# A change to a kernel

A Trainium2 kernel in raw Bass. Each change is traced through the code before it is run; then its result is given, and at the end why.

## The inputs

From the reference program:

~~~python
kernel_name = 'mk_conv_seq_d2_conv_nchw512_r4_d43c47'
~~~

The reference program's inputs, by name, type and shape:

~~~text
x: float32 [2, 128, 56, 56]
L0_conv_w_qs: float32 [128, 128]
L0_conv_b_qs: float32 [128]
L0_conv_w_vs: float32 [128, 128]
L0_conv_b_vs: float32 [128]
L0_conv_mix_w: float32 [2, 16]
L0_conv_w_out: float32 [128, 128]
L0_conv_bn_gamma: float32 [128]
L0_conv_bn_beta: float32 [128]
L1_conv_gamma: float32 [1, 128, 1, 1]
L1_conv_w_qkv: float32 [384, 128]
L1_conv_w_out: float32 [128, 128]
L1_conv_cpb_w0: float32 [32, 2]
L1_conv_cpb_b0: float32 [32]
L1_conv_cpb_w1: float32 [32, 32]
L1_conv_cpb_b1: float32 [32]
L1_conv_cpb_w2: float32 [8, 32]
L1_conv_cpb_b2: float32 [8]
~~~

## The kernel

This version passes the check below. Parts that the changes do not touch are left out, as marked.

~~~python
import numpy as np
import concourse.bass as bass
from concourse import mybir
from contextlib import ExitStack
F32, F16, BF16 = mybir.dt.float32, mybir.dt.float16, mybir.dt.bfloat16
ALU, ACT, AX = mybir.AluOpType, mybir.ActivationFunctionType, mybir.AxisListType
NB, C, H, W = 2, 128, 56, 56
N = H * W
HP = H // 2
NP = HP * HP
QB = 8 * W
ROWS8 = H // 8
QT = 2 * W
TILES = QB // QT
QT0 = 128
HD = 16
D = 2 * H - 1
DR = D + 1
TROWS = 4
TC = TROWS * D
ROUNDS = DR // (4 * TROWS)
BROWS = H + 7
MROWS = H + 6
SPLIT = 31
HALF = NP // 2
INV_BN = float(np.float32(1.0) / np.sqrt(np.float32(1.0 + 1e-5)))
LN_EPS = 1e-5
MAXROW = 48
QW, KW, VW, OW, BV, BQ, BK, WG = 0, 256, 512, 576, 704, 768, 770, 772
C_ID, C_SEL, C_FLIP, C_ONE, C_QM, C_KM, C_MEAN, C_EPS, CW = 0, 128, 132, 188, 189, 191, 193, 321, 322
S_W0Y, S_W0X, S_W1, S_W2, S_B0, S_B1, S_B2, S_WQ, S_BQ, S_GBN, S_BETA, S_GLN, SW = (
    0, 128, 256, 384, 512, 513, 514, 515, 643, 644, 645, 646, 647)
B_SUM, B_MEAN, B_LOG, B_TOP, B_EXP, B_DEN, B_GBN, BW = 0, 2, 4, 20, 28, 44, 52, 53
A_Q, A_K, AW = 0, 2, 4
NET = [(step - depth, depth) for step in range(ROUNDS + 2) for depth in (2, 1, 0) if 0 <= step - depth < ROUNDS]
NET_HIDDEN = [layer for layer in NET if layer[1] < 2]
RING, RING0, PV = 3, 4, 7
PRE, POST = 14, 14
GROUPS0, GROUPS1 = 4, 2
FIRST1 = NB * GROUPS0 * ROWS8
class Unit:
    def __init__(self, i):
        self.i = i
        self.biased = i >= FIRST1
        groups = GROUPS1 if self.biased else GROUPS0
        k = i - FIRST1 if self.biased else i
        self.group = i // ROWS8
        self.b, self.g, self.u = k // (groups * ROWS8), k // ROWS8 % groups, k % ROWS8
        self.tiles = 28 if self.biased else 7
        self.keys = 128 if self.biased else QT
        if self.biased:
            self.work = [(p, t, c) for p in range(2) for t in range(TILES) for c in range(7)]
            return
        self.wide = 3 + (self.u + 1) % 2
        self.tile0 = QT0 // 2 * (self.u % 2)
        self.slot = 2 * ((4 * self.group + self.u // 2) % 2) + self.u % 2
        self.work = [(t, c) for t in range(self.wide) for c in range(2)]
    def queries(self, t):
        return QT0 // 2 if self.u == ROWS8 - 1 and t == 3 else QT0
UNITS = [Unit(i) for i in range(FIRST1 + NB * GROUPS1 * ROWS8)]
BASE = [0]
for unit in UNITS:
    BASE.append(BASE[-1] + unit.tiles)
STEPS = [(unit, kt) for unit in UNITS for kt in range(unit.tiles)]
LAST = len(STEPS)
HALVES = (2, 3, 0, 1)
class Plan:
    def __init__(self):
        self.pairs = {(s, w): [] for s in range(-PRE, LAST + POST) for w in "ab"}
        self.jobs = {(s, w): [] for s in range(-PRE, LAST + POST) for w in "ab"}
        self.deal_pairs()
        self.place_jobs()
        self.number()
    def start(self, i):
        return BASE[i] if i >= 0 else -7
    def window(self, unit):
        first, end = self.start(unit.i - 1) - 1, BASE[unit.i] - 1
        if not unit.biased and 0 < unit.u < ROWS8 - 1:
            return (first, end - 1) if unit.u % 2 else (first - 1, end)
        return first - (not unit.biased and unit.u > 0), end
    def deal_pairs(self):
        for unit in UNITS:
            places = [(s, w) for s in range(*self.window(unit)) for w in ("ab" if unit.biased else "a")]
            for k, what in enumerate(unit.work):
                self.pairs[places[k * len(places) // len(unit.work)]].append((unit, k, what))
    def place_jobs(self):
        def put(s, w, *job):
            self.jobs[s, w if 0 <= s < LAST and STEPS[s][0].biased else "b"].append(job)
        for n in range(2):
            put(-13 + n, "b", "k", 0, n, 0)
        put(-11, "b", "v", 0, 0)
        for unit in UNITS:
            i = unit.i
            at = self.start(i - 1) - (4 if unit.biased else 6) + (i == 0)
            for p in range(2 if unit.biased else 1):
                put(at, "b", "q", i, p)
            if unit.biased:
                put(BASE[i] - 10 if i > FIRST1 else BASE[i] - 1, "a", "s", i, 0)
                put(BASE[i] - 1, "a", "s", i, 1)
            else:
                put(BASE[i] - 1, "b", "s", i, 0)
            put(BASE[i + 1] + (10 if i >= FIRST1 else 9), "b", "o", i)
        for n in range(len(NET)):
            put(n, "b", "n", n)
        put(2, "b", "x", 0)
        put(4, "b", "x", 1)
        for group in range(1, len(UNITS) // ROWS8):
            first = UNITS[group * ROWS8]
            if not first.biased:
                at = BASE[first.i - 3]
                put(at, "b", "k", group, 0, 0)
                put(at + 2, "b", "k", group, 1, 0)
                put(at + 4, "b", "v", group, 0)
                continue
            before = range(BASE[first.i - 4], BASE[first.i - 2] + UNITS[first.i - 2].tiles - 3)
            todo = [("k", group, n, p) for n in range(7) for p in range(2)] + [("v", group, m) for m in range(4)]
            for k, job in enumerate(todo):
                put(before[k * len(before) // len(todo)], "b", *job)
        for b in range(NB):
            first = FIRST1 + b * GROUPS1 * ROWS8
            steps = range(BASE[first - 6], BASE[first - 4])
            for n in range(7):
                at = steps[2 * n * len(steps) // 14]
                put(at, "b", "m", b, n)
                put(at + 1, "b", "w", b, n)
    def number(self):
        self.ring, self.nth = {}, {}
        self.order, count = [], {}
        for s in range(-PRE, LAST + POST):
            for w in "ab":
                for unit, k, what in self.pairs[s, w]:
                    for r in range(2 if unit.biased else 4):
                        self.add(("c", unit.i, k, r), count)
                for job in self.jobs[s, w]:
                    self.add(job, count)
    def add(self, job, count):
        self.ring[job] = len(self.order)
        kind = "stack" if job[0] in "qk" else job[0]
        self.nth[job] = count.get(kind, 0)
        count[kind] = self.nth[job] + 1
        self.order.append(job)
    def last(self, kind, match):
        return max(self.nth[j] + 1 for j in self.order if j[0] in kind and match(j))
PLAN = Plan()
def bank_of(job):
    return RING0 + PLAN.ring[job] % RING
def build(nc, x, small, mixes, consts, wg0, wg1, out):
    ctx = ExitStack()
    with ctx:
        def sb(name, shape, dt=F32):
            return ctx.enter_context(nc.sbuf_tensor(name, shape, dt))
        def sem(name):
            return ctx.enter_context(nc.semaphore(name))
# ... lines 154 to 163 left out
        keys = [sb(f"keys{k}", [128, 2, 28 * 128], F16) for k in range(2)]
# ... lines 165 to 167 left out
        projected = sb("projected", [128, 2, QB])
# ... lines 169 to 172 left out
        maxes0 = sb("maxes0", [QT0, 2, 4, 4, 2])
        maxes1 = sb("maxes1", [QT, 2, TILES, 2, 7])
        negmax0 = sb("negmax0", [QT0, 2, 4, 128], F16)
        negmax1 = sb("negmax1", [QT, 2, TILES, 128], F16)
        sums = [sb(f"sums{k}", [128, QB]) for k in range(2)]
        den = sb("den", [QT, 4, TILES])
        rden = sb("rden", [QT, 4, TILES])
        rwide = sb("rwide", [128, QB])
        flip = sb("flip", [QT, W], F16)
        lnt = sb("lnt", [128, 2, QB])
        bstage = sb("bstage", [128, 4, BROWS * W], F16)
        mstage = sb("mstage", [128, 2, 2, MROWS * W], BF16)
        P = ctx.enter_context(nc.psum_tensor("P", [128, 8, 512], F32))
        early = mstage[:, :, :, :].rearrange("p a s n -> p (a s n)").bitcast(F32)
        pooled = [early[:, 0:NP], early[:, 4100:4100 + NP]]
        mix = early[:, 800:800 + 1024]
        pos = early[:, 1824:1824 + 5 * DR].rearrange("p (a n) -> p a n", n=DR)
        tall = early[:, 2400:2400 + H * HP].rearrange("p (y x) -> p y x", x=HP)
        posq = early[:, 4000:4000 + 4 * ROUNDS]
        narrow = [early[:, 5000 + 256 * k:5256 + 256 * k].rearrange("p (a s j) -> p a s j", a=2, j=32) for k in range(2)]
        flat = bstage[:, :, :].rearrange("p s n -> p (s n)")
        tab_hi, tab_lo = flat[:, 0:ROUNDS * TC], flat[:, ROUNDS * TC:2 * ROUNDS * TC]
        tab_bf = flat[:, 2 * ROUNDS * TC:3 * ROUNDS * TC].bitcast(BF16)
        lots = flat[:, 3 * ROUNDS * TC:3 * ROUNDS * TC + 10 * 448].bitcast(F32).rearrange("p (a n) -> p a n", n=448)
        keys0 = [keys[1][:, 0, k * NP:(k + 1) * NP] for k in range(2)]
        vals0 = [vals[1][:, 7 * k:7 * k + 7, :, :] for k in range(2)]
        t_hi = nc.dram_tensor("t_hi", (8, DR * D), F16)
        t_lo = nc.dram_tensor("t_lo", (8, DR * D), F16)
        t_bf = nc.dram_tensor("t_bf", (8, DR * D), BF16)
        g_bias = nc.dram_tensor("g_bias", (8, QT, D * W), F16)
        g_max = nc.dram_tensor("g_max", (8, QT, (D - 1) * W), BF16)
        d_den = nc.dram_tensor("d_den", (4, QB), F32)
        d_rden = nc.dram_tensor("d_rden", (4, QB), F32)
        small_loaded, mix_loaded, x_loaded = sem("small_loaded"), sem("mix_loaded"), [sem("x_loaded0"), sem("x_loaded1")]
        wg_loaded, wg_ready, wout_ready = [sem("wg_loaded0"), sem("wg_loaded1")], sem("wg_ready"), sem("wout_ready")
        blank, marks_loaded = sem("blank"), sem("marks_loaded")
        cleared, xacc_made = sem("cleared"), sem("xacc_made")
        pool_steps, pooled_made = [sem("pool_steps0"), sem("pool_steps1")], sem("pooled_made")
        pos_made, pos_steps, logs_made = sem("pos_made"), sem("pos_steps"), sem("logs_made")
        net_mm, net_act, net_dve = sem("net_mm"), sem("net_act"), sem("net_dve")
        table_made, table_stored, spread = sem("table_made"), sem("table_stored"), sem("spread")
        sums_of_x, pi_mm, pi_act, pi_dve, pi_made = (
            sem("sums_of_x"), sem("pi_mm"), sem("pi_act"), sem("pi_dve"), sem("pi_made"))
        proj_made, copied, high_made, stacked = (sem(n) for n in ("proj_made", "copied", "high_made", "stacked"))
        vproj, vals_made = sem("vproj"), sem("vals_made")
        ln_mean, ln_cent, ln_sq, ln_var, ln_own, ln_inv, ln_done = (sem(n) for n in (
# ... lines 219 to 221 left out
        st_made, exp_done, pv_done = sem("st_made"), sem("exp_done"), sem("pv_done")
        sums_made, den_out, den_in, rden_made, rden_out, rden_in = (sem(n) for n in (
            "sums_made", "den_out", "den_in", "rden_made", "rden_out", "rden_in"))
        scaled_made, yproj, added = sem("scaled_made"), sem("yproj"), sem("added")
# ... lines 226 to 233 left out
        def key_columns(group, p, n, rows):
            return keys[group % 2][rows, p, n * 512:(n + 1) * 512].rearrange("k (a c) -> k a c", c=64)[:, :, 0:W]
        def stack_source(job):
            if job[0] == "q":
                unit = UNITS[job[1]]
                return src[unit.b][:, unit.u * QB:(unit.u + 1) * QB], job[2], QB
            first = UNITS[job[1] * ROWS8]
            if first.biased:
                return src[first.b][:, job[2] * QB:(job[2] + 1) * QB], job[3], QB
            return pooled[first.b][:, job[2] * HALF:(job[2] + 1) * HALF], 0, HALF
        def group_of(job):
            return UNITS[job[1]].group if job[0] in "qso" else job[1]
        def is_biased(group):
            return group >= NB * GROUPS0
        def loads(group):
            nth = group // 2 + 1
            return 16 * (5 * min(nth, NB * GROUPS0 // 2) + max(0, nth - NB * GROUPS0 // 2))
        def load_group(eng, group):
            k = group % 2
            if is_biased(group):
                eng.dma_start(wg[k][:, :], wg1[(group - NB * GROUPS0) % GROUPS1]).then_inc(wg_loaded[k], 16)
                return
            packed = wg0[group % GROUPS0]
            eng.dma_start(wg[k][:, :], packed).then_inc(wg_loaded[k], 16)
            for s in range(4):
                p, r = s // 2, s % 2
                eng.dma_start(quarter[k][32 * s:32 * s + 24, :], packed[64 * r:64 * r + 24, BQ + p:BK + p + 1])\
                    .then_inc(wg_loaded[k], 16)
        block = ctx.enter_context(nc.Block())
        @block.sync
        def _(sp):
# ... lines 265 to 293 left out
            def stage_max(i, p):
                unit = UNITS[i]
                rows = g_max[4 * unit.g + 2 * p:4 * unit.g + 2 * p + 2, :, unit.u * QB:unit.u * QB + MROWS * W]
                sp.dma_start(mstage[0:QT, p, :, :], rows.rearrange("s p n -> p s n")).then_inc(mbias_in[p], 16)
            def stage_rows(i, lo, hi, arrived):
                unit = UNITS[i]
                rows = g_bias[4 * unit.g:4 * unit.g + 4, :, unit.u * QB + lo * W:unit.u * QB + hi * W]
                sp.dma_start(bstage[0:QT, :, lo * W:hi * W], rows.rearrange("s p n -> p s n")).then_inc(arrived, 16)
# ... lines 302 to 307 left out
            for i in range(FIRST1 - 1, len(UNITS)):
# ... lines 309 to 312 left out
                if i + 2 < len(UNITS):
                    sp.wait_ge(neg_made[0], FIRST1 + k + 2)
                    stage_max(i + 2, 0)
                if i >= FIRST1 and i + 1 < len(UNITS):
# ... lines 317 to 326 left out
            unit = UNITS[-1]
            sp.wait_ge(added, len(UNITS))
            sp.dma_start(out[unit.b][:, unit.u * QB:(unit.u + 1) * QB],
                         xacc[:, unit.b * N + unit.u * QB:unit.b * N + (unit.u + 1) * QB]).then_inc(out_stored, 16)
            sp.wait_ge(out_stored, NB * ROWS8 * 16)
        @block.gpsimd
        def _(pool):
            G = nc.gpsimd
# ... lines 335 to 345 left out
            def scale_weights(group):
                k = group % 2
                pool.wait_ge(wg_loaded[k], loads(group))
                if is_biased(group):
                    qb, kb, n = wg[k][:, BQ:BQ + 2], wg[k][:, BK:BK + 2], 2
                    one = cst[:, C_ONE:C_ONE + 1]
                    G.tensor_scalar(wg[k][:, KW:KW + 256], wg[k][:, KW:KW + 256], HD ** -0.5, None, ALU.mult)
                else:
                    qb, kb, n = quarter[k][:, 0:1], quarter[k][:, 2:3], 1
                    one = marks[:, 3:4]
                    blocks = wg[k][:, QW:QW + 512].rearrange("c (s j) -> c s j", j=64)
                    G.tensor_scalar(narrow[k][:, 0, :, 0:24], blocks[:, 0:4, 0:24], 1.0, None, ALU.mult)
                    G.tensor_scalar(narrow[k][:, 1, :, 0:24], blocks[:, 4:8, 0:24], HD ** -0.5, None, ALU.mult)
                G.tensor_scalar(biases[k][:, A_Q:A_Q + n], qb, 1.0, None, ALU.mult)
                G.tensor_scalar(biases[k][:, A_K:A_K + n], kb, HD ** -0.5, one, ALU.mult, ALU.add).then_inc(wg_ready, 1)
            def weigh_output(group):
                first = UNITS[group * ROWS8]
                k, at = group % 2, 2 * first.g + first.b
                pool.wait_ge(pi_made, 1)
                G.tensor_scalar(wg[k][:, OW:OW + 128], wg[k][:, OW:OW + 128], pi[:, at:at + 1], None, ALU.mult)\
                    .then_inc(wout_ready, 1)
            def normalise(s):
                if s - 1 in BASE[1:]:
                    j = BASE.index(s - 1) - 1
                    pool.wait_ge(sums_made, j + 1)
                    pool.dma_start(d_den[:, :], sums[j % 2][HD:128:32, :]).then_inc(den_out, 16)
                if s - 2 in BASE[1:]:
                    j = BASE.index(s - 2) - 1
                    pool.wait_ge(den_out, 16 * (j + 1))
                    pool.dma_start(den[:, :, :], d_den[:, :].rearrange("s (p a) -> p s a", a=TILES)).then_inc(den_in, 16)
                if s - 5 in BASE[1:]:
                    j = BASE.index(s - 5) - 1
                    pool.wait_ge(rden_made, j + 1)
                    pool.dma_start(d_rden[:, :].rearrange("s (p a) -> p s a", a=TILES), rden[:, :, :]).then_inc(rden_out, 16)
                if s - 6 in BASE[1:]:
                    j = BASE.index(s - 6) - 1
                    pool.wait_ge(rden_out, 16 * (j + 1))
                    if j:
                        pool.wait_ge(yproj, j)
                    pool.dma_start(rwide[:, :], d_rden[:, :].unsqueeze(1).broadcast_to([4, 32, QB])).then_inc(rden_in, 16)
                if s - 8 in BASE[1:]:
                    j = BASE.index(s - 8) - 1
                    pool.wait_ge(rden_in, 16 * (j + 1))
                    G.tensor_tensor(rwide[:, :], sums[j % 2][:, :], rwide[:, :], ALU.mult).then_inc(scaled_made, 1)
            def stack(job):
                _, p, width = stack_source(job)
                group, n = group_of(job), PLAN.nth[job]
                k, c = group % 2, "qk".index(job[0])
                mask = cst[:, (C_QM, C_KM)[c] + 1:(C_QM, C_KM)[c] + 2] if is_biased(group) else marks[:, 2 * c:2 * c + 1]
                f, h = projected[:, n % 2, 0:width], high[:, 0:width]
                pool.wait_ge(copied, n + 1)
                if n:
                    pool.wait_ge(stacked, n)
                G.tensor_scalar(h, f, mask, None, ALU.mult).then_inc(high_made, 1)
                if job[0] == "q":
                    unit = UNITS[job[1]]
                    o = q_stack[:, 2 * (unit.i % 2) + p if unit.biased else unit.slot, :]
                elif is_biased(group):
                    pool.wait_ge(cleared, 3 if k == 0 else 5)
                    o = key_columns(group, p, job[2], slice(0, 128))
                    f, h = (a.rearrange("k (a c) -> k a c", c=W) for a in (f, h))
                else:
                    o = keys0[k][:, job[2] * HALF:(job[2] + 1) * HALF]
                pool.wait_ge(high_made, n + 1)
                G.tensor_tensor(o, f, h, ALU.add).then_inc(stacked, 1)
            def clear_second(k):
                G.memset(keys[k][:, :, :], 0.0)
                G.memset(vals[k][:, :, :, :], 0.0).then_inc(cleared, 1)
                pool.wait_ge(cleared, 2 + 2 * k)
                G.memset(vals[k][0:W, :, :, HD:HD + 1], 1.0)
                G.memset(vals[k][64:64 + W, :, :, HD:HD + 1], 1.0).then_inc(cleared, 1)
                pool.wait_ge(cleared, 3 + 2 * k)
            def pool_source(b):
                img = src[b][:, :].rearrange("c (y x) -> c y x", x=W)
                px = pooled[b].rearrange("c (y x) -> c y x", x=HP)
                own = pool_steps[1]
                pool.wait_ge(x_loaded[b], 16)
                pool.wait_ge(pooled_made, 1)
                G.tensor_tensor(tall, img[:, :, 0::2], img[:, :, 1::2], ALU.add).then_inc(own, 1)
                pool.wait_ge(own, 1)
                G.tensor_tensor(tall[:, :, 1:HP], tall[:, :, 1:HP], img[:, :, 1:W - 2:2], ALU.add).then_inc(own, 1)
                pool.wait_ge(own, 2)
# ... lines 428 to 430 left out
                pool.wait_ge(own, 4)
                G.tensor_scalar(pooled[b], pooled[b], 1.0 / 9.0, None, ALU.mult).then_inc(own, 1)
                pool.wait_ge(own, 5)
                G.tensor_scalar(px[:, 0, :], px[:, 0, :], 1.5, None, ALU.mult).then_inc(own, 1)
                pool.wait_ge(own, 6)
                G.tensor_scalar(px[:, :, 0], px[:, :, 0], 1.5, None, ALU.mult).then_inc(pooled_made, 1)
            pool.wait_ge(small_loaded, 32)
            pool.wait_ge(marks_loaded, 8 * 16)
            scale_weights(0)
            for s in range(-PRE, LAST + POST):
                normalise(s)
                for w in "ab":
                    for job in PLAN.jobs[s - 1, w] if s > -PRE else []:
                        if job[0] in "qk":
                            stack(job)
                if s == -1:
                    scale_weights(1)
                if s == 5:
                    clear_second(0)
                if s == 10:
                    weigh_output(0)
                    weigh_output(1)
                if s == BASE[8]:
                    pool_source(1)
                if s == BASE[FIRST1 + 1] + 9:
                    clear_second(1)
                for group in range(2, len(UNITS) // ROWS8):
                    if s == BASE[(group - 1) * ROWS8 + 1] + 3:
                        pool.wait_ge(yproj, (group - 1) * ROWS8)
                        load_group(pool, group)
                        scale_weights(group)
                        if not is_biased(group):
                            weigh_output(group)
        @block.tensor
        def _(pe):
            mm = nc.tensor.matmul
            def free(job):
                n = PLAN.ring[job] - RING
                if n < 0:
                    return
                last = PLAN.order[n]
                count = PLAN.nth[last] + 1
                if last[0] == "c":
                    pe.wait_ge(max_done, count)
                elif last[0] in "qk":
                    pe.wait_ge(copied, count)
                elif last[0] == "v":
                    pe.wait_ge(vals_made, count)
                elif last[0] == "s":
                    pe.wait_ge(shifted, count)
                elif last[0] == "o":
                    pe.wait_ge(added, count)
                elif last[0] == "n":
                    pe.wait_ge(net_act, count)
                elif last[0] == "m":
                    pe.wait_ge(ln_cent, count)
                elif last[0] == "w":
                    pe.wait_ge(ln_own, count)
                elif last[1] == 0:
# ... lines 490 to 492 left out
            def stacks_ready(unit, k):
                if k == 0:
                    pe.wait_ge(stacked, 1 + max(PLAN.nth["q", unit.i, int(unit.biased)],
                                                PLAN.last("k", lambda j: j[1] == unit.group) - 1))
                elif not unit.biased and unit.u < ROWS8 - 1 and k == 6:
                    pe.wait_ge(stacked, 1 + PLAN.nth["q", unit.i + 1, 0])
            def first_pass0(unit, k, what, r):
                t, c = what
                if r == 0:
                    stacks_ready(unit, k)
                job, h = ("c", unit.i, k, r), HALVES[r]
                free(job)
                rows = slice(32 * h, 32 * h + 24)
                at, size = unit.slot * QB + unit.tile0 + t * QT0, unit.queries(t)
                mm(P[0:size, bank_of(job), 0:HALF], q_flat[rows, at:at + size],
                   keys0[unit.group % 2][rows, c * HALF:(c + 1) * HALF], start=True, stop=True).then_inc(scores_made, 1)
            def first_pass1(unit, k, what):
                p, t, c = what
                stacks_ready(unit, k)
                for r in range(2):
                    job = ("c", unit.i, k, r)
                    free(job)
                    o = P[0:QT, bank_of(job), 0:QB]
                    rows = slice(64 * r, 64 * r + 48)
                    mm(o.rearrange("q (a n) -> q a n", n=W), q_stack[rows, 2 * (unit.i % 2) + p, t * QT:(t + 1) * QT],
                       key_columns(unit.group, p, c, rows), start=True, stop=True).then_inc(scores_made, 1)
# ... lines 519 to 549 left out
            def values(s):
                unit, kt = STEPS[s]
                pe.wait_ge(exp_done, 2 * s + 2)
                if kt == 0:
                    pe.wait_ge(vals_made, PLAN.last("v", lambda j: j[1] == unit.group))
                    if unit.i:
                        pe.wait_ge(sums_made, unit.i)
                kr = unit.keys
                table = vals[unit.group % 2] if unit.biased else vals0[unit.group % 2]
# ... lines 559 to 566 left out
            def project(job):
# ... lines 568 to 577 left out
                if first.biased:
                    pe.wait_ge(ln_done, ROWS8 * (first.b + 1))
                elif job[0] == "k":
                    pe.wait_ge(pooled_made, first.b + 1)
                else:
                    pe.wait_ge(x_loaded[first.b], 16)
                free(job)
                mm(P[:, bank_of(job), 0:width], weights, tokens, start=True, stop=True)\
                    .then_inc(proj_made, 1)
            def project_values(job):
                _, group, m = job
                first = UNITS[group * ROWS8]
                if first.biased:
                    pe.wait_ge(ln_done, ROWS8 * (first.b + 1))
                else:
                    pe.wait_ge(pooled_made, first.b + 1)
                free(job)
                tokens = src[first.b] if first.biased else pooled[first.b]
# ... lines 596 to 602 left out
            def turn_maxima(job):
                _, i, p = job
                unit = UNITS[i]
                pe.wait_ge(neg_made[p], 1 + (i - FIRST1 if p else i))
                free(job)
                bank = bank_of(job)
# ... lines 609 to 624 left out
            def project_out(job):
                _, j = job
                unit = UNITS[j]
                if not unit.biased:
                    pe.wait_ge(wout_ready, unit.group + 1)
                pe.wait_ge(scaled_made, j + 1)
                free(job)
                mm(P[:, bank_of(job), 0:QB], wg[unit.group % 2][:, OW:OW + 128], rwide[:, :], start=True, stop=True)\
                    .then_inc(yproj, 1)
            def network(job):
# ... lines 635 to 637 left out
                if depth:
                    pe.wait_ge(net_dve, NET_HIDDEN.index((r, depth - 1)) + 1)
                    free(job)
                    w = (S_W1, S_W2)[depth - 1]
# ... lines 642 to 665 left out
            def moment(job):
                kind, b, n = job
                if kind == "m":
                    pe.wait_ge(added, GROUPS0 * ROWS8 * (b + 1))
                    free(job)
                    mm(P[:, bank_of(job), 0:QB], mean, xacc[:, b * N + n * QB:b * N + (n + 1) * QB], start=True, stop=True)\
                        .then_inc(ln_mean, 1)
                else:
                    pe.wait_ge(ln_sq, ROWS8 * b + n + 1)
                    free(job)
                    mm(P[:, bank_of(job), 0:QB], mean, lnt[:, 0, :], start=True, stop=True).then_inc(ln_var, 1)
            def beside(s, w):
                for job in PLAN.jobs[s, w]:
                    if job[0] in "qk":
                        project(job)
                    elif job[0] == "v":
                        project_values(job)
                    elif job[0] == "s":
                        turn_maxima(job)
                    elif job[0] == "o":
                        project_out(job)
                    elif job[0] == "n":
                        network(job)
                    elif job[0] == "x":
                        mixture(job)
                    else:
                        moment(job)
# ... lines 693 to 731 left out
        def _(act):
            A = nc.scalar.activation
            act.wait_ge(small_loaded, 32)
            def residual(b):
                act.wait_ge(x_loaded[b], 16)
                A(xacc[:, b * N:(b + 1) * N], src[b][:, :], ACT.Identity, bias=sml[:, S_BETA:S_BETA + 1]).then_inc(xacc_made, 1)
            act.wait_ge(pos_steps, 1)
            A(pos[:, 2, :], pos[:, 1, :], ACT.Ln, bias=1.0).then_inc(logs_made, 1)
            def exponentials(s, p):
                unit, kt = STEPS[s]
                kr = unit.keys
                act.wait_ge(st_made, 2 * s + p + 1)
                if p == 0 and s >= 3:
                    act.wait_ge(pv_done, s - 2)
                A(probs[0:kr, s % 3, 2 * p:2 * p + 2, :], P[0:kr, 2 * p:2 * p + 2, 0:QB], ACT.Exp).then_inc(exp_done, 1)
            def take_projection(job):
                _, p, width = stack_source(job)
                k, n = group_of(job) % 2, PLAN.nth[job]
                at = (A_Q, A_K)["qk".index(job[0])] + p
                act.wait_ge(proj_made, n + 1)
                if n >= 2:
                    act.wait_ge(stacked, n - 1)
                A(projected[:, n % 2, 0:width], P[:, bank_of(job), 0:width], ACT.Identity, bias=biases[k][:, at:at + 1])\
                    .then_inc(copied, 1)
            def shift(job):
                _, i, p = job
                act.wait_ge(neg_turned, PLAN.nth[job] + 1)
                A(q_two[i % 2][:, p, :], P[:, bank_of(job), 0:QB], ACT.Copy).then_inc(shifted, 1)
            def network(job):
                n = job[1]
                r, depth = NET[n]
                act.wait_ge(net_mm, n + 1)
                if r and depth < 2:
                    act.wait_ge(net_dve, NET_HIDDEN.index((r - 1, depth)) + 1)
                elif r:
                    act.wait_ge(table_made, 3 * r)
                b = (S_B0, S_B1, S_B2)[depth]
                A(lots[:, depth, 0:TC], P[:, bank_of(job), 0:TC], ACT.Identity, bias=sml[:, b:b + 1]).then_inc(net_act, 1)
            def mixture(job):
                if job[1] == 0:
                    act.wait_ge(pi_mm, 1)
                    A(bar[:, B_MEAN:B_MEAN + 2], P[:, bank_of(job), 0:2], ACT.Identity, bias=sml[:, S_BQ:S_BQ + 1],
                      scale=1.0 / N).then_inc(pi_act, 1)
                else:
                    act.wait_ge(pi_dve, 4)
                    A(bar[:, B_EXP:B_EXP + 16], bar[:, B_LOG:B_LOG + 16], ACT.Exp).then_inc(pi_act, 1)
            def moment(job):
                kind, b, n = job
                nth = ROWS8 * b + n
                if kind == "m":
                    act.wait_ge(ln_cent, nth + 1)
                    if nth:
                        act.wait_ge(ln_var, nth)
                    A(lnt[:, 0, :], src[b][:, n * QB:(n + 1) * QB], ACT.Square).then_inc(ln_sq, 1)
                else:
                    act.wait_ge(ln_var, nth + 1)
                    if nth:
                        act.wait_ge(ln_done, nth)
                    A(lnt[:, 1, :], P[:, bank_of(job), 0:QB], ACT.Ln, bias=cst[:, C_EPS:C_EPS + 1]).then_inc(ln_own, 1)
                    act.wait_ge(ln_own, nth + 1)
                    A(lnt[:, 1, :], lnt[:, 1, :], ACT.Exp, scale=-0.5).then_inc(ln_inv, 1)
            def beside(s, w):
                for job in PLAN.jobs[s, w]:
                    if job[0] in "qk":
                        take_projection(job)
                    elif job[0] == "s":
                        shift(job)
                    elif job[0] == "n":
                        network(job)
                    elif job[0] == "x":
                        mixture(job)
                    elif job[0] in "mw":
                        moment(job)
            for s in range(-PRE, LAST + POST):
                for p, w in enumerate("ab"):
                    if 0 <= s < LAST:
                        exponentials(s, p)
                    if p == 0 and s - 1 in BASE[1:]:
                        j = BASE.index(s - 1) - 1
                        act.wait_ge(pv_done, s - 1)
                        if j >= 2:
                            act.wait_ge(scaled_made, j - 1)
                        A(sums[j % 2][:, :], P[:, PV, 0:QB], ACT.Copy).then_inc(sums_made, 1)
                    beside(s, w)
                if s in (1, 6):
                    residual(s // 6)
        @block.vector
        def _(dve):
            V = nc.vector
            def pool_source(b):
                img = src[b][:, :].rearrange("c (y x) -> c y x", x=W)
                px = pooled[b].rearrange("c (y x) -> c y x", x=HP)
                own = pool_steps[0]
                dve.wait_ge(x_loaded[b], 16)
                V.tensor_tensor(tall, img[:, :, 0::2], img[:, :, 1::2], ALU.add).then_inc(own, 1)
                dve.wait_ge(own, 1)
                V.tensor_tensor(tall[:, :, 1:HP], tall[:, :, 1:HP], img[:, :, 1:W - 2:2], ALU.add).then_inc(own, 1)
                dve.wait_ge(own, 2)
# ... lines 830 to 832 left out
                dve.wait_ge(own, 4)
                V.tensor_scalar(pooled[b], pooled[b], 1.0 / 9.0, None, ALU.mult).then_inc(own, 1)
                dve.wait_ge(own, 5)
                V.tensor_scalar(px[:, 0, :], px[:, 0, :], 1.5, None, ALU.mult).then_inc(own, 1)
                dve.wait_ge(own, 6)
                V.tensor_scalar(px[:, :, 0], px[:, :, 0], 1.5, None, ALU.mult).then_inc(pooled_made, 1)
            def first_pass0(unit, k, what):
                t, c = what
                size, n = unit.queries(t), unit.wide
                for r in range(4):
# ... lines 843 to 845 left out
                    V.tensor_reduce(out=maxes0[0:size, unit.i % 2, t, HALVES[r], c:c + 1],
                                    in_=P[0:size, bank_of(job), 0:HALF], op=ALU.max, axis=AX.X).then_inc(max_done, 1)
                if k + 1 == len(unit.work):
                    dve.wait_ge(max_done, PLAN.nth["c", unit.i, k, 3] + 1)
                    if unit.i:
                        dve.wait_ge(neg_turned, PLAN.nth["s", unit.i - 1, 0] + 1)
                    V.tensor_reduce(out=negmax0[:, unit.i % 2, 0:n, 24::32], in_=maxes0[:, unit.i % 2, 0:n, :, :],
                                    op=ALU.max, axis=AX.X, negate=True).then_inc(neg_made[0], 1)
            def first_pass1(unit, k, what):
                p, t, c = what
                if (t, c) == (0, 0):
                    dve.wait_ge(mbias_in[p], 16 * (unit.i - FIRST1 + 1))
                for r in range(2):
                    job = ("c", unit.i, k, r)
# ... lines 860 to 873 left out
            def settle(n):
                while waiting and PLAN.ring[waiting[0]] <= n:
                    job = waiting.pop(0)
                    if job[0] == "w":
                        normed(job)
                    elif job[0] == "n":
                        network(job)
                    else:
                        mixture_end()
# ... lines 883 to 898 left out
            def add_up(job):
# ... lines 900 to 908 left out
                else:
                    V.scalar_tensor_tensor(out=acc, in0=y, scalar=bar[:, B_GBN:B_GBN + 1], in1=acc,
                                           op0=ALU.mult, op1=ALU.add).then_inc(added, 1)
            def network(job):
                n = job[1]
                r, depth = NET[n]
                dve.wait_ge(net_act, n + 1)
                if depth < 2:
                    if r:
                        dve.wait_ge(net_mm, NET.index((r - 1, depth + 1)) + 1)
                    V.scalar_tensor_tensor(out=lots[:, 3 + depth, 0:TC], in0=lots[:, depth, 0:TC], scalar=0.1,
                                           in1=lots[:, depth, 0:TC], op0=ALU.mult, op1=ALU.max).then_inc(net_dve, 1)
                    return
                cols = slice(r * TC, (r + 1) * TC)
# ... lines 923 to 927 left out
            def mixture_begin(job):
                dve.wait_ge(pi_mm, 2)
                V.tensor_copy(bar[:, B_LOG:B_LOG + 16], P[:, bank_of(job), 0:16]).then_inc(pi_dve, 1)
                dve.wait_ge(pi_dve, 1)
                V.tensor_tensor(bar[:, B_TOP:B_TOP + 8], bar[:, own], bar[:, partner], ALU.max).then_inc(pi_dve, 1)
                dve.wait_ge(pi_dve, 2)
                V.tensor_tensor(bar[:, own], bar[:, own], bar[:, B_TOP:B_TOP + 8], ALU.subtract).then_inc(pi_dve, 1)
                V.tensor_tensor(bar[:, partner], bar[:, partner], bar[:, B_TOP:B_TOP + 8], ALU.subtract).then_inc(pi_dve, 1)
            def mixture_end():
                dve.wait_ge(pi_act, 2)
                V.tensor_tensor(bar[:, B_DEN:B_DEN + 8], bar[:, B_EXP:B_EXP + 8], bar[:, B_EXP + 8:B_EXP + 16], ALU.add)\
                    .then_inc(pi_dve, 1)
                dve.wait_ge(pi_dve, 5)
                V.reciprocal(bar[:, B_TOP:B_TOP + 8], bar[:, B_DEN:B_DEN + 8]).then_inc(pi_dve, 1)
                dve.wait_ge(pi_dve, 6)
                V.tensor_tensor(pi[:, :], bar[:, B_EXP:B_EXP + 8], bar[:, B_TOP:B_TOP + 8], ALU.mult).then_inc(pi_made, 1)
            def centre(job):
                _, b, n = job
                dve.wait_ge(ln_mean, ROWS8 * b + n + 1)
                V.tensor_tensor(src[b][:, n * QB:(n + 1) * QB], xacc[:, b * N + n * QB:b * N + (n + 1) * QB],
                                P[:, bank_of(job), 0:QB], ALU.subtract).then_inc(ln_cent, 1)
            def normed(job):
                _, b, n = job
                cols = slice(n * QB, (n + 1) * QB)
                dve.wait_ge(ln_inv, ROWS8 * b + n + 1)
                V.scalar_tensor_tensor(out=src[b][:, cols], in0=src[b][:, cols], scalar=sml[:, S_GLN:S_GLN + 1],
                                       in1=lnt[:, 1, :], op0=ALU.mult, op1=ALU.mult).then_inc(ln_done, 1)
            def beside(s, w):
                for job in PLAN.jobs[s, w]:
                    settle(PLAN.ring[job] - RING)
                    if job[0] in "wn":
                        waiting.append(job)
                    elif job[0] == "v":
                        place_values(job)
                    elif job[0] == "o":
                        add_up(job)
                    elif job[0] == "m":
                        centre(job)
                    elif job == ("x", 1):
                        mixture_begin(job)
                        waiting.append(job)
            V.memset(P[:, PV, :], 0.0)
            V.memset(negmax0[:, :, :, :], 0.0)
# ... lines 971 to 977 left out
            V.scalar_tensor_tensor(out=pos[:, 1, :], in0=pos[:, 0, :], scalar=-1.0, in1=pos[:, 0, :],
                                   op0=ALU.mult, op1=ALU.max).then_inc(pos_steps, 1)
            V.tensor_scalar(pos[:, 3, :], pos[:, 0, :], 1.0, -1.0, ALU.min, ALU.max).then_inc(pos_steps, 1)
            for s in range(-PRE, LAST + POST):
                for w in "ab":
                    for group in PLAN.pairs[s, w]:
                        (first_pass1 if group[0].biased else first_pass0)(*group)
                    settle(len(PLAN.order))
                    beside(s, w)
                if s == 0:
                    for b in range(NB):
                        dve.wait_ge(x_loaded[b], 16)
                        V.tensor_reduce(out=bar[:, B_SUM + b:B_SUM + b + 1], in_=src[b][:, :], op=ALU.add, axis=AX.X)\
                            .then_inc(sums_of_x, 1)
                if s == -2:
                    dve.wait_ge(logs_made, 1)
                    dve.wait_ge(pos_steps, 2)
                    V.tensor_tensor(pos[:, 4, :], pos[:, 2, :], pos[:, 3, :], ALU.mult).then_inc(pos_steps, 1)
                    dve.wait_ge(pos_steps, 3)
                    for j in range(4):
                        q = slice(32 * j, 32 * j + 32)
                        last = V.tensor_copy(posq[q, :].rearrange("p (r a) -> p r a", a=TROWS),
                                             pos[q, 4, :].rearrange("p (r b a) -> p r b a", b=4, a=TROWS)[:, :, j, :])
                    last.then_inc(pos_steps, 1)
                for j in (j for j in range(len(UNITS)) if s == BASE[j + 1] + 4):
                    dve.wait_ge(den_in, 16 * (j + 1))
                    V.reciprocal(rden[:, :, :], den[:, :, :]).then_inc(rden_made, 1)
            settle(len(PLAN.order))
def kernel(**inputs):
    import numpy as _np
    import concourse.bacc as _bacc
    from concourse import mybir as _mybir
    from concourse.bass_utils import run_bass_kernel_spmd as _run
    a = {k: _np.asarray(v) for k, v in inputs.items()}
    f = _np.float32
    def pack(wq, bq, wk, bk, wv, bv, wo, groups, heads_of, width, part_of):
        blocks = 48 // width if width == 16 else 4
        w = _np.zeros((groups, 128, WG), f)
        for g in range(groups):
            for s in range(4):
                h, part, p, r = heads_of(g, s), part_of(s), s // 2, s % 2
                rows = slice(h * 16 + part * width, h * 16 + part * width + width)
# ... lines 1020 to 1028 left out
                w[g, :, BV + 16 * s:BV + 16 * s + 16] = bv[head]
        return w
    zero = _np.zeros(128, f)
    wq, bq = a['L0_conv_w_qs'], a['L0_conv_b_qs']
# ... lines 1033 to 1077 left out
    args = [nc.dram_tensor(n, v.shape, _mybir.dt.from_np(v.dtype), kind="ExternalInput").ap() for n, v in arrays.items()]
    args.append(nc.dram_tensor("out_0", (NB, C, N), _mybir.dt.float32, kind="ExternalOutput").ap())
# ... lines 1080 to 1083 left out
~~~

## The check

Each version is built for the chip and then run in the instruction-level simulator with its race detector on. The run must end, and the outputs must be finite and agree with the reference within bounds. A version can fail by a data race, a semaphore race, a deadlock, NaN or inf, wrong values, a read of memory that it has not written, or a refusal by the build. The simulator fills memory that was never written with NaN and refuses most reads of bytes that still belong to an earlier tile.

## Change 1, to the kernel above

~~~diff
--- before.py
+++ after.py
@@ -36,6 +36,7 @@
 NET_HIDDEN = [layer for layer in NET if layer[1] < 2]
 RING, RING0, PV = 3, 4, 7
 PRE, POST = 14, 14
+SLOW, SUMS0 = 38, 8
 GROUPS0, GROUPS1 = 4, 2
 FIRST1 = NB * GROUPS0 * ROWS8
 class Unit:
@@ -64,6 +65,25 @@
 STEPS = [(unit, kt) for unit in UNITS for kt in range(unit.tiles)]
 LAST = len(STEPS)
 HALVES = (2, 3, 0, 1)
+def stages(i):
+    gap = min(6, max(2, SLOW - i)) if i < FIRST1 else 2
+    before = STAGES[-1] if STAGES else {}
+    at = {"copied": BASE[i + 1] + 1}
+    def follow(stage, step, other):
+        at[stage] = max(step, before.get(other, step))
+    follow("stored", at["copied"], "loaded")
+    follow("loaded", at["stored"] + gap, "inverted")
+    follow("inverted", at["loaded"] + gap, "stored_back")
+    follow("stored_back", at["inverted"] + 1, "widened")
+    follow("widened", at["stored_back"] + gap, "projected")
+    at["multiplied"] = at["widened"] + gap
+    at["projected"] = at["multiplied"] + 1
+    return at
+STAGES = []
+for unit in UNITS:
+    STAGES.append(stages(unit.i))
+def at_stage(stage, s):
+    return [i for i, steps in enumerate(STAGES) if steps[stage] == s]
 class Plan:
     def __init__(self):
         self.pairs = {(s, w): [] for s in range(-PRE, LAST + POST) for w in "ab"}
@@ -99,7 +119,7 @@
                 put(BASE[i] - 1, "a", "s", i, 1)
             else:
                 put(BASE[i] - 1, "b", "s", i, 0)
-            put(BASE[i + 1] + (10 if i >= FIRST1 else 9), "b", "o", i)
+            put(STAGES[i]["projected"], "b", "o", i)
         for n in range(len(NET)):
             put(n, "b", "n", n)
         put(2, "b", "x", 0)
@@ -107,7 +127,7 @@
         for group in range(1, len(UNITS) // ROWS8):
             first = UNITS[group * ROWS8]
             if not first.biased:
-                at = BASE[first.i - 3]
+                at = BASE[first.i - 3] + 6
                 put(at, "b", "k", group, 0, 0)
                 put(at + 2, "b", "k", group, 1, 0)
                 put(at + 4, "b", "v", group, 0)
@@ -194,6 +214,9 @@
         tab_hi, tab_lo = flat[:, 0:ROUNDS * TC], flat[:, ROUNDS * TC:2 * ROUNDS * TC]
         tab_bf = flat[:, 2 * ROUNDS * TC:3 * ROUNDS * TC].bitcast(BF16)
         lots = flat[:, 3 * ROUNDS * TC:3 * ROUNDS * TC + 10 * 448].bitcast(F32).rearrange("p (a n) -> p a n", n=448)
+        early_sums = keys[0][:, :, :].rearrange("p a n -> p (a n)").bitcast(F32).rearrange("p (k n) -> p k n", n=QB)
+        def sums_of(j):
+            return early_sums[:, j % SUMS0, :] if j < SLOW else sums[j % 2][:, :]
         keys0 = [keys[1][:, 0, k * NP:(k + 1) * NP] for k in range(2)]
         vals0 = [vals[1][:, 7 * k:7 * k + 7, :, :] for k in range(2)]
         t_hi = nc.dram_tensor("t_hi", (8, DR * D), F16)
@@ -365,28 +388,29 @@
                 G.tensor_scalar(wg[k][:, OW:OW + 128], wg[k][:, OW:OW + 128], pi[:, at:at + 1], None, ALU.mult)\
                     .then_inc(wout_ready, 1)
             def normalise(s):
-                if s - 1 in BASE[1:]:
-                    j = BASE.index(s - 1) - 1
-                    pool.wait_ge(sums_made, j + 1)
-                    pool.dma_start(d_den[:, :], sums[j % 2][HD:128:32, :]).then_inc(den_out, 16)
-                if s - 2 in BASE[1:]:
-                    j = BASE.index(s - 2) - 1
-                    pool.wait_ge(den_out, 16 * (j + 1))
-                    pool.dma_start(den[:, :, :], d_den[:, :].rearrange("s (p a) -> p s a", a=TILES)).then_inc(den_in, 16)
-                if s - 5 in BASE[1:]:
-                    j = BASE.index(s - 5) - 1
-                    pool.wait_ge(rden_made, j + 1)
-                    pool.dma_start(d_rden[:, :].rearrange("s (p a) -> p s a", a=TILES), rden[:, :, :]).then_inc(rden_out, 16)
-                if s - 6 in BASE[1:]:
-                    j = BASE.index(s - 6) - 1
+                for j in at_stage("multiplied", s):
+                    pool.wait_ge(rden_in, 16 * (j + 1))
+                    G.tensor_tensor(rwide[:, :], sums_of(j), rwide[:, :], ALU.mult).then_inc(scaled_made, 1)
+                for j in at_stage("widened", s):
                     pool.wait_ge(rden_out, 16 * (j + 1))
                     if j:
                         pool.wait_ge(yproj, j)
                     pool.dma_start(rwide[:, :], d_rden[:, :].unsqueeze(1).broadcast_to([4, 32, QB])).then_inc(rden_in, 16)
-                if s - 8 in BASE[1:]:
-                    j = BASE.index(s - 8) - 1
-                    pool.wait_ge(rden_in, 16 * (j + 1))
-                    G.tensor_tensor(rwide[:, :], sums[j % 2][:, :], rwide[:, :], ALU.mult).then_inc(scaled_made, 1)
+                for j in at_stage("stored_back", s):
+                    pool.wait_ge(rden_made, j + 1)
+                    if j:
+                        pool.wait_ge(rden_in, 16 * j)
+                    pool.dma_start(d_rden[:, :].rearrange("s (p a) -> p s a", a=TILES), rden[:, :, :]).then_inc(rden_out, 16)
+                for j in at_stage("loaded", s):
+                    pool.wait_ge(den_out, 16 * (j + 1))
+                    if j:
+                        pool.wait_ge(rden_made, j)
+                    pool.dma_start(den[:, :, :], d_den[:, :].rearrange("s (p a) -> p s a", a=TILES)).then_inc(den_in, 16)
+                for j in at_stage("stored", s):
+                    pool.wait_ge(sums_made, j + 1)
+                    if j:
+                        pool.wait_ge(den_in, 16 * j)
+                    pool.dma_start(d_den[:, :], sums_of(j)[HD:128:32, :]).then_inc(den_out, 16)
             def stack(job):
                 _, p, width = stack_source(job)
                 group, n = group_of(job), PLAN.nth[job]
@@ -409,6 +433,8 @@
                 pool.wait_ge(high_made, n + 1)
                 G.tensor_tensor(o, f, h, ALU.add).then_inc(stacked, 1)
             def clear_second(k):
+                if k == 0:
+                    pool.wait_ge(scaled_made, SLOW)
                 G.memset(keys[k][:, :, :], 0.0)
                 G.memset(vals[k][:, :, :, :], 0.0).then_inc(cleared, 1)
                 pool.wait_ge(cleared, 2 + 2 * k)
@@ -445,7 +471,7 @@
                             stack(job)
                 if s == -1:
                     scale_weights(1)
-                if s == 5:
+                if s == STAGES[SLOW - 1]["multiplied"] + 3:
                     clear_second(0)
                 if s == 10:
                     weigh_output(0)
@@ -455,9 +481,11 @@
                 if s == BASE[FIRST1 + 1] + 9:
                     clear_second(1)
                 for group in range(2, len(UNITS) // ROWS8):
-                    if s == BASE[(group - 1) * ROWS8 + 1] + 3:
+                    done = STAGES[(group - 1) * ROWS8 - 1]["projected"]
+                    if s == done + 1:
                         pool.wait_ge(yproj, (group - 1) * ROWS8)
                         load_group(pool, group)
+                    if s == done + 5:
                         scale_weights(group)
                         if not is_biased(group):
                             weigh_output(group)
@@ -806,12 +834,13 @@
                 for p, w in enumerate("ab"):
                     if 0 <= s < LAST:
                         exponentials(s, p)
-                    if p == 0 and s - 1 in BASE[1:]:
-                        j = BASE.index(s - 1) - 1
+                    for j in at_stage("copied", s) if p == 0 else []:
                         act.wait_ge(pv_done, s - 1)
-                        if j >= 2:
+                        if SUMS0 <= j < SLOW:
+                            act.wait_ge(scaled_made, j - SUMS0 + 1)
+                        elif j >= SLOW + 2:
                             act.wait_ge(scaled_made, j - 1)
-                        A(sums[j % 2][:, :], P[:, PV, 0:QB], ACT.Copy).then_inc(sums_made, 1)
+                        A(sums_of(j), P[:, PV, 0:QB], ACT.Copy).then_inc(sums_made, 1)
                     beside(s, w)
                 if s in (1, 6):
                     residual(s // 6)
@@ -999,8 +1028,10 @@
                         last = V.tensor_copy(posq[q, :].rearrange("p (r a) -> p r a", a=TROWS),
                                              pos[q, 4, :].rearrange("p (r b a) -> p r b a", b=4, a=TROWS)[:, :, j, :])
                     last.then_inc(pos_steps, 1)
-                for j in (j for j in range(len(UNITS)) if s == BASE[j + 1] + 4):
+                for j in at_stage("inverted", s):
                     dve.wait_ge(den_in, 16 * (j + 1))
+                    if j:
+                        dve.wait_ge(rden_out, 16 * j)
                     V.reciprocal(rden[:, :, :], den[:, :, :]).then_inc(rden_made, 1)
             settle(len(PLAN.order))
 def kernel(**inputs):
~~~

### Trace

1. The diff, in order.
 - Constants `SLOW, SUMS0 = 38, 8`.
 - `stages(i)`, `STAGES`, `at_stage`: a step table per unit.
 - `"o"` jobs move to `STAGES[i]["projected"]`.
 - Unbiased k/v jobs for groups 1 to 7 move 6 steps later.
 - `early_sums`: eight F32 slices over `keys[0]`; `sums_of(j)` uses them for j < 38.
 - `normalise` is reordered, with added waits on `rden_in`, `rden_made`, `den_in`.
 - `clear_second(0)` waits `scaled_made` 38 and moves from step 5.
 - Group load and scaling move to `done + 1` and `done + 5`.
 - ACT's copy into `sums_of(j)` has new waits.
 - DVE's reciprocal moves to `inverted`, with a wait on `rden_out`.

2. The table. FIRST1 = 56, 84 units, BASE[i] = 7i up to 56, then 28 apart.
 - Unit 0 (gap 6): copied and stored 8, loaded 14, inverted 20, stored_back 21, widened 27, multiplied 33, projected 34.
 - Unit 1: 15, 21, 27, 28, 34, 40, 41. From there the period is 7: projected = 34 + 7j, up to unit 32 (258).
 - Unit 33 (gap 5): stored 239, loaded 244, inverted 249, stored_back 251, widened 258, multiplied 263, projected 264.
 - Unit 34: 246, 250, 254, 258, 264, 268, 269. Unit 35: 253, 256, 259, 264, 269, 272, 273.
 - Unit 36: 260, 262, 264, 269, 273, 275, 276. Unit 37: 267, 269, 271, 273, 276, 278, 279.
 - Unit 83: projected is BASE[84] + 11 = LAST + 11, inside `LAST + POST` = LAST + 14.
 - The loops reach every stage, and every `put` key exists.

3. Does `early_sums` fit? `keys[0]` is 2·3584 = 7168 F16 per partition, which is 3584 F32 = 8·448, exact. The slices start at multiples of 1792 bytes, so F32 alignment holds relative to the tensor. `[HD:128:32, :]` on the view gives partitions 16, 48, 80, 112, stepped through dim 0, as the Trainium skill's SBUF page requires for an SBUF operand. ACT writes an SBUF destination and GpSimd reads SBUF only; both are legal.

4. Who else uses `keys[0]` before the clear? `keys0` lives in `keys[1]`, `vals0` in `vals[1]`. `key_columns` is called for biased groups only; even groups 8 and 10 use `keys[0]`. Group 8 k jobs start at BASE[52] = 364. `clear_second(0)` now runs at 278 + 3 = 281, and `stack` still has `pool.wait_ge(cleared, 3 ...)`. The second clear comes at BASE[57] + 9 = 429, so the `cleared` counts 2, 3, 4, 5 keep their order. Omitted lines might touch `keys[0]`; nothing printed does.

5. Can the memset overtake a reader? The last slice readers are the store of unit 37 and its multiply. `pool.wait_ge(scaled_made, SLOW)` gives 38, i.e. units 0 to 37 multiplied; the pool waited `den_out` for unit 37 at `loaded`. ACT's writes precede `sums_made`, which the pool waited on. Closed by those lines.

6. Reuse of the slices. For j = 8 ACT waits `scaled_made` 1 (unit 0); for j = 37, 30 (unit 29, the same slot 5). j = 38 and 39 take fresh `sums[0]` and `sums[1]` without a wait; j = 40 waits 39, which is unit 38 finished. A scaled unit's denominator store has also landed, since the pool's chain waits `den_out`, `rden_out`, `rden_in`. Steps: unit 0 multiplied at 33, unit 8 copied at 64. No race and no stall.

7. Shared single buffers now overlap across units, so each needs its own guard.
 - `d_den`: store j waits `den_in` 16j.
 - `den`: load j waits `rden_made` j.
 - `rden`: DVE waits `rden_out` 16j.
 - `d_rden`: stored_back waits `rden_in` 16j.
 - `rwide`: widening waits `yproj` j, and PE's projection j-1 follows the in-place multiply j-1.
 All five are complete. The DMA page of the Trainium skill warns that two in-flight DMAs on one semaphore can satisfy a wait early. Here load j+1 cannot issue before `rden_made` j+1, which follows DVE's wait on `den_in`; store j+1 waits `den_in`, issued after the `den_out` wait. Likewise stored_back j+1 waits `rden_in` of j, itself issued after the `rden_out` wait. One DMA per semaphore at a time.

8. Could equal steps deadlock? Widened j shares a step with projected j-1 in steady state: 34 for units 1 and 0. The pool stops in `normalise(34)` until PE runs `o(0)` at 34. That needs `scaled_made` 1, given at 33, and a free bank, which depends on DVE or ACT work up to step 34. Work at 34 needing stack jobs of 33 would close a cycle, but q jobs sit at BASE+1 and k/v at BASE+6, +1, +3; 33 is BASE+5, with none.

9. Transition collisions.
 - Step 244: loaded 33 waits `rden_made` 33, from DVE's inversion of unit 32 at the end of 244. DVE needs `den_in` 33 (loaded at 238) and `rden_out` 32 (stored back at 238), plus step 244's `o(30)`, multiplied at 243. The pool's own widened 31 precedes loaded in the code.
 - Step 264: inverted 36 needs `rden_out` of unit 35, stored back at 264 after widened 34, which waits `o(33)` at 264; multiplied 33 was 263. Inversion comes after `beside` on DVE, so the order is acyclic.
 - 269, 273, 276: widened 35, 36, 37 pair with projected 34, 35, 36, whose multiplies were 268, 272, 275. At 273 `widened` precedes `stored_back` 37, whose `rden_in` 37 needs it. Sound.

10. Do the PE score reads still meet q in time? An unbiased unit i's q job (i from 2 on) is at BASE[i-2]+1, stacked at pool step +2; its first pairs are at BASE[i-1]-2. The k == 6 read waits for unit i+1's q, stacked at BASE[i-1]+2, and falls at BASE[i-1]+4. No pool wait between depends on a later PE step.

11. Weights. Group 2: done = 76, load 77, scale 81, k at BASE[11]+6 = 83, q of unit 14 at 85, `o(14)` at 132. Group 6: 269, 270, 274, k at 279. Group 8: done 354, scale 359, k from 364. Group 9: done 403, scale 408, k far later. Each load still waits `yproj` for all units of the group that held the slot. `wout_ready` stays in group order. Second k at BASE[first-2]+1, stacked before the group's pairs at BASE[first-1]-1. The first maxima staging into `mstage`, where `narrow` and `pooled` live, is in omitted lines; its guard cannot be checked.

12. Downstream: moments wait `added` 28 and 56; units 27 and 55 are projected at 223 and 403, while those moments start at 350 and BASE[64] = 616. ACT's PV copy stays at BASE+1 with `pv_done` s-1, and PE's `sums_made` wait is unchanged.

13. Weighing: no printed fault remains. The riskiest new access is the running sums in `keys[0]`, closed by `pool.wait_ge(scaled_made, SLOW)` together with ACT's wait `j - SUMS0 + 1`. The forecast is a pass, with some risk left in the omitted staging lines.

Verdict before the run: it passes the check (chance of passing: 86 in 100).

### Result

The version passed the check. It also gave the right result on a Trainium2 chip.

## Why change 1 passed

A near version deadlocked:

~~~text
DeadlockException: Deadlock detected!
simulate(): machine quiescent with 23 timeline(s) still parked — deadlock:
  Core 0: PL waits for an instruction of its own.
  Core 0: PL is stuck at I-1181 (DMACopy, kernel.py:397): rden_in (Sem156) is 512 and must be >= 528. PL I-1187 (DMACopy, kernel.py:392) would add 16, but comes 4 instructions after this wait, on the same engine; 51 more instructions would add to it.
  Core 0: SP is stuck at I-114 (EventSemaphore, just before kernel.py:314): proj_made (Sem129) is 51 and must be >= 80. PE I-8686 (Matmult, kernel.py:607) would add 1, but comes 74 instructions after I-8572, where PE is stuck; 132 more instructions would add to it.
[cut]
~~~

From that version to this one:

~~~diff
--- before.py
+++ after.py
@@ -68,13 +68,19 @@
 def stages(i):
     gap = min(6, max(2, SLOW - i)) if i < FIRST1 else 2
-    copied, stored = BASE[i + 1] + 1, BASE[i + 1] + 1
-    loaded = stored + gap
-    inverted = loaded + gap
-    stored_back = inverted + 1
-    widened = stored_back + gap
-    multiplied = widened + gap
-    return dict(copied=copied, stored=stored, loaded=loaded, inverted=inverted, stored_back=stored_back,
-                widened=widened, multiplied=multiplied, projected=multiplied + 1)
-STAGES = [stages(unit.i) for unit in UNITS]
+    before = STAGES[-1] if STAGES else {}
+    at = {"copied": BASE[i + 1] + 1}
+    def follow(stage, step, other):
+        at[stage] = max(step, before.get(other, step))
+    follow("stored", at["copied"], "loaded")
+    follow("loaded", at["stored"] + gap, "inverted")
+    follow("inverted", at["loaded"] + gap, "stored_back")
+    follow("stored_back", at["inverted"] + 1, "widened")
+    follow("widened", at["stored_back"] + gap, "projected")
+    at["multiplied"] = at["widened"] + gap
+    at["projected"] = at["multiplied"] + 1
+    return at
+STAGES = []
+for unit in UNITS:
+    STAGES.append(stages(unit.i))
 def at_stage(stage, s):
     return [i for i, steps in enumerate(STAGES) if steps[stage] == s]
~~~

The weakest place is the shrinking gap near `SLOW`. From unit 33 on, `gap` falls below 6, so a unit's stages can catch up with its predecessor's. The pool issues in order, and `if j: pool.wait_ge(rden_in, 16 * j)` at `stored_back` needs the previous unit's widening DMA to have been issued already.

In the near version nothing bounded the steps. Unit 32 (gap 6) goes 232, 238, 244, 245, widened 251. Unit 33 (gap 5) goes 239, 244, 249, `stored_back` 250. At step 250 the pool waits for 16·33 = 528, while only units 0 to 31 have been widened, giving 512. Those are the message's values, and the DMA that would add 16 comes 4 instructions later on the same engine.

This version writes `follow("stored_back", at["inverted"] + 1, "widened")`, so unit 33 stores back at max(250, 251) = 251. Within that step `normalise` runs its "widened" loop before "stored_back", so the increment is issued before the wait. The other `follow` lines do the same for `d_den`, `den`, `rden` and `rwide`. The rule comes from the code and the message: an in-order engine must not wait for its own later instruction.

The trace in hindsight. The forecast was right. Steps 2, 7 and 9 carry it: the table with 251 for unit 33, the five buffer guards, and the order "At 273 `widened` precedes `stored_back` 37". The case that deadlocked in the near version, `stored_back` of unit 33 against `widened` of unit 32 (both at step 251 here), was tabulated for unit 33 but never examined, and step 13 ranked the `keys[0]` slices riskiest instead.

Step 10 is false in "its first pairs are at BASE[i-1]-2": that holds for unbiased units with even `u` from 2 to 6; for odd `u`, for `u` = 0 and for biased units it is BASE[i-1]-1. The conclusion stands.

Steps 4 and 11 rested partly on left-out lines (other users of `keys[0]`, the first maxima staging). The pass shows no fault there in the simulator, and the chip run gave the right result.

To carry over. When a change software-pipelines stages over single buffers with unit-dependent gaps, recount the units where the gap shrinks and check that each wait of an in-order engine that its own instruction satisfies comes after the issue of that instruction, including the loop order within a shared step.
